# A change to a kernel

A Trainium2 kernel in Tile. Each change is traced through the code before it is run; then its result is given, and at the end why.

## The inputs

From the reference program:

~~~python
kernel_name = 'mk_adaln_d1_jaxref_r4_99c1df'
~~~

The reference program's inputs, by name, type and shape:

~~~text
L0_attn_u: float32 [16, 1024, 256]
L0_attn_log_A: float32 [256]
L0_attn_W_B: float32 [256, 256]
L0_attn_b_B: float32 [256]
L0_attn_W_C: float32 [256, 256]
L0_attn_b_C: float32 [256]
L0_attn_W_D: float32 [256, 256]
L0_attn_b_D: float32 [256]
L0_attn_log_dt: float32 [1]
L0_ffn_W_fc: float32 [1024, 256]
L0_ffn_W_proj: float32 [256, 1024]
L0_c: float32 [16, 256]
L0_wmod: float32 [256, 1536]
~~~

## The kernel

This version passes the check below.

~~~python
from contextlib import ExitStack
import numpy as np
import concourse.bass as bass
import concourse.tile as tile
from concourse import mybir
from concourse._compat import with_exitstack
from concourse.masks import make_identity
F32 = mybir.dt.float32
F32R = mybir.dt.float32r
AF = mybir.ActivationFunctionType
ALU = mybir.AluOpType
PSUM = bass.MemoryType.PSUM
P = 128
D = 256
KD = D // P
FF = 1024
KF = FF // P
NB = 16
T = 1024
TT = 512
SUB = TT // P
TILES = NB * T // TT
EPS = 1e-5
HIDB = 4
OB = 4
BETA, THRESHOLD, STEPS = 0.9, 1.0, 5
def spikes(y):
    one, mem, count = np.float32(THRESHOLD), np.float32(0), 0
    for _ in range(STEPS):
        reset = np.float32(mem - one > 0)
        mem = np.float32(np.float32(np.float32(BETA) * mem) + y) - reset * one
        count += int(mem - one > 0)
    return count
def spike_levels():
    levels = []
    for k in range(1, STEPS + 1):
        lo, hi = 0, int(np.float32(4.0).view(np.int32))
        while hi - lo > 1:
            mid = (lo + hi) // 2
            if spikes(np.int32(mid).view(np.float32)) < k:
                lo = mid
            else:
                hi = mid
        levels.append(float(np.int32(lo).view(np.float32)))
    return levels
class InOrder:
    def __init__(self, tc, engine):
        self.tc, self.engine = tc, engine
    def __getattr__(self, name):
        issue = getattr(self.engine, name)
        def issue_in_order(*args, **kwargs):
            return self.tc.keep_in_program_order(issue(*args, **kwargs))
        return issue_in_order
@with_exitstack
def adaln_kernel(ctx: ExitStack, tc: tile.TileContext, x, xq, w_bT, w_cT, w_dT, w_fcT, w_projT, cols,
                 wmod, out):
    nc = tc.nc
    V, S, PE, G, Q = (InOrder(tc, e) for e in (nc.vector, nc.scalar, nc.tensor, nc.gpsimd, nc.sync))
    levels = spike_levels()
    const = ctx.enter_context(tc.tile_pool(name="const", bufs=1))
    dram = ctx.enter_context(tc.tile_pool(name="dram", bufs=1, space=bass.MemoryType.DRAM))
    io = ctx.enter_context(tc.tile_pool(name="io", bufs=2))
    work = ctx.enter_context(tc.tile_pool(name="work", bufs=2))
    small = ctx.enter_context(tc.tile_pool(name="small", bufs=4))
    ps_f = ctx.enter_context(tc.tile_pool(name="ps_f", bufs=4, space=PSUM))
    ps_y = ctx.enter_context(tc.tile_pool(name="ps_y", bufs=2, space=PSUM))
    ps_p = ctx.enter_context(tc.tile_pool(name="ps_p", bufs=2, space=PSUM))
    def split(hi, lo, src, E=V):
        S.activation(hi, src, AF.Copy)
        E.tensor_tensor(lo, src, hi.bitcast(F32), ALU.subtract)
    xts, xqs = {}, {}
    def load(t):
        if t >= TILES:
            return
        xts[t] = io.tile([P, KD, TT], F32, tag="x", name=f"x_{t}", bufs=2)
        Q.dma_start(out=xts[t], in_=x[t])
    def load_q(t):
        if t >= TILES:
            return
        xqs[t] = io.tile([P, SUB, D], F32, tag="xq", name=f"xq_{t}", bufs=2)
        Q.dma_start(out=xqs[t], in_=xq[t])
    col = const.tile([P, KD * NB + 4 * KD + 1], F32, name="col")
    Q.dma_start(out=col, in_=cols)
    cs = col[:, 0:KD * NB].rearrange("p (k b) -> p k b", k=KD)
    la, bb, bc, bd = (col[:, KD * (NB + n):KD * (NB + n + 1)] for n in range(4))
    ldt = col[:, KD * (NB + 4):]
    wm1 = work.tile([P, KD, 3 * D], F32, tag="hid", name="wm1", bufs=HIDB)
    wm2 = work.tile([P, KD, 3 * D], F32, tag="hid", name="wm2", bufs=HIDB)
    wm_v = wmod.rearrange("(k p) n -> p k n", p=P)
    load_q(0)
    Q.dma_start(out=wm1[:, :, 0:D], in_=wm_v[:, :, 0:D])
    fb, fcm, fd = (work.tile([P, KD, D], F32, tag="relu", name=n, bufs=3) for n in ("fb", "fc", "fd"))
    Q.dma_start(out=fb, in_=w_bT.rearrange("(k p) n -> p k n", p=P))
    Q.dma_start(out=wm1[:, :, D:2 * D], in_=wm_v[:, :, D:2 * D])
    Q.dma_start(out=fd, in_=w_dT.rearrange("(k p) n -> p k n", p=P))
    Q.dma_start(out=wm1[:, :, 2 * D:], in_=wm_v[:, :, 2 * D:3 * D])
    Q.dma_start(out=fcm, in_=w_cT.rearrange("(k p) n -> p k n", p=P))
    load_q(1)
    load(0)
    Q.dma_start(out=wm2, in_=wm_v[:, :, 3 * D:])
    ff = work.tile([P, KD, FF], F32, tag="hid", name="ff", bufs=HIDB)
    Q.dma_start(out=ff, in_=w_fcT.rearrange("(k p) n -> p k n", p=P))
    load_q(2)
    load(1)
    load_q(3)
    ident = const.tile([P, P], F32, name="ident")
    make_identity(nc, ident)
    wb = const.tile([P, 2, KD, D], F32R, name="wb")
    wc = const.tile([P, 2, KD, D], F32R, name="wc")
    wd = const.tile([P, 2, KD, D], F32R, name="wd")
    wf = const.tile([P, 2, KD, FF], F32R, name="wf")
    wp = const.tile([P, 2, KF, D], F32R, name="wp")
    bias_b = const.tile([P, KD, NB], F32, name="bias_b")
    bias_f = const.tile([P, KF, NB], F32, name="bias_f")
    s1 = const.tile([P, KD, NB], F32, name="s1")
    s2 = const.tile([P, KD, NB], F32, name="s2")
    sa = const.tile([P, KD, NB], F32, name="sa")
    sb = const.tile([P, KD, NB], F32, name="sb")
    ga = const.tile([P, KD, NB], F32, name="ga")
    gac = const.tile([P, KD, NB], F32, name="gac")
    gb = const.tile([P, KD, NB], F32, name="gb")
    sil = const.tile([P, KD, NB], F32, name="sil")
    edt = const.tile([P, 1], F32, name="edt")
    ea = const.tile([P, KD], F32, name="ea")
    z = const.tile([P, KD], F32, name="z")
    abar = const.tile([P, KD], F32, name="abar")
    def silu_c():
        S.activation(sil, cs, AF.Exp, scale=-1.0)
        S.activation(edt, ldt, AF.Exp)
        S.activation(ea, la, AF.Exp)
        V.tensor_scalar(sil, sil, 1.0, None, ALU.add)
        V.reciprocal(sil, sil)
        V.tensor_tensor(sil, sil, cs, ALU.mult)
    def decay_steps():
        yield V.tensor_scalar(z, ea, edt, -1.0, ALU.mult, ALU.mult)
        yield V.tensor_scalar(z, z, -104.0, 1.0 / 256, ALU.max, ALU.mult)
        factor, r = 1.0, z
        for n in range(9, 1, -1):
            factor *= n
            yield V.scalar_tensor_tensor(abar, r, factor, z, ALU.add, ALU.mult)
            r = abar
        yield V.tensor_scalar(abar, abar, 1.0 / factor, None, ALU.mult)
        for _ in range(8):
            yield V.scalar_tensor_tensor(abar, abar, 2.0, abar, ALU.add, ALU.mult)
        yield V.tensor_scalar(abar, abar, 1.0, None, ALU.add)
    steps = decay_steps()
    def decay(n):
        for _ in range(n):
            next(steps, None)
    def columns(wm, which, name):
        ps = ps_f.tile([P, KD, NB], F32, tag="ps_f", name=f"ps_{name}")
        for m in range(KD):
            at = which * D + m * P
            for k in range(KD):
                PE.matmul(ps[:, m], lhsT=wm[:, k, at:at + P], rhs=sil[:, k], start=k == 0, stop=k == KD - 1)
        return ps
    def clipped(ps, dst, up, factor):
        S.activation(up, ps, AF.Abs)
        V.tensor_scalar(up, up, 0.25, factor, ALU.max, ALU.mult)
        V.tensor_scalar(dst, ps, 0.0, 2.0, ALU.is_ge, ALU.mult)
        V.scalar_tensor_tensor(dst, dst, -1.0, up, ALU.add, ALU.mult)
    PASSES = ((0, 0), (1, 0), (0, 1))
    def products(ps, w, v, first, last, stationary_w, passes=PASSES, shared=False):
        for n, (i, j) in enumerate(passes):
            for k in range(2):
                a, c = w(i, k), v(j, k)
                PE.matmul(ps, lhsT=a if stationary_w else c, rhs=c if stationary_w else a,
                          start=first and n == 0 and k == 0, stop=last and n == len(passes) - 1 and k == 1,
                          skip_group_check=shared)
    norms = {}
    class Norm:
        pass
    def blocks_of(x):
        return lambda s: x[:, s]
    def moments(key, src, between=lambda: None, blocks=range(SUB)):
        if key not in norms:
            n = norms[key] = Norm()
            n.sts = [small.tile([P, 6], F32, tag=f"st{s}{key[0]}", name=f"st_{key}_{s}", bufs=2)
                     for s in range(SUB)]
        for s in blocks:
            V.bn_stats(norms[key].sts[s], src(s))
            between()
    def aggregate(key):
        n = norms[key]
        n.mv = small.tile([P, SUB, 2], F32, tag="mv", name=f"mv_{key}")
        for s in range(SUB):
            V.bn_aggr(n.mv[:, s], n.sts[s])
    def root_in(key, E):
        n = norms[key]
        n.v = small.tile([P, SUB], F32, tag="v", name=f"v_{key}")
        n.m = small.tile([P, SUB], F32, tag="m", name=f"m_{key}")
        E.tensor_scalar(n.v, n.mv[:, :, 1], EPS, 1.0, ALU.add, ALU.mult)
        E.tensor_scalar(n.m, n.mv[:, :, 0], -1.0, 1.0, ALU.mult, ALU.mult)
    def root(key):
        n = norms[key]
        n.q = small.tile([P, SUB], F32, tag="q", name=f"q_{key}")
        S.activation(n.q, n.v, AF.Sqrt)
    def root_inverse(key):
        q = norms[key].q
        V.reciprocal(q, q)
    def newton(key, E, between=lambda: None):
        n = norms[key]
        n.e = small.tile([P, SUB], F32, tag="e", name=f"e_{key}")
        n.r = small.tile([P, SUB], F32, tag="r", name=f"r_{key}")
        E.tensor_tensor(n.e, n.q, n.q, ALU.mult)
        between()
        E.tensor_tensor(n.e, n.e, n.v, ALU.mult)
        between()
        E.tensor_scalar(n.e, n.e, -0.5, 1.5, ALU.mult, ALU.add)
        between()
        E.tensor_tensor(n.r, n.q, n.e, ALU.mult)
        between()
        E.tensor_tensor(n.m, n.m, n.r, ALU.mult)
    def root_in_v(key):
        n = norms[key]
        n.v = small.tile([P, SUB], F32, tag="v", name=f"v_{key}")
        V.tensor_scalar(n.v, n.mv[:, :, 1], EPS, 1.0, ALU.add, ALU.mult)
    def newton_v(key, between=lambda: None):
        n = norms[key]
        n.e, n.r, n.m = (small.tile([P, SUB], F32, tag=tag, name=f"{tag}_{key}") for tag in "erm")
        V.reciprocal(n.q, n.q)
        between()
        V.tensor_tensor(n.e, n.q, n.q, ALU.mult)
        between()
        V.scalar_tensor_tensor(n.e, n.e, -0.5, n.v, ALU.mult, ALU.mult)
        between()
        V.scalar_tensor_tensor(n.r, n.e, 1.5, n.q, ALU.add, ALU.mult)
        between()
        V.scalar_tensor_tensor(n.m, n.mv[:, :, 0], -1.0, n.r, ALU.mult, ALU.mult)
    def normalise(key, src):
        n = norms.pop(key)
        xn = work.tile([P, SUB, D], F32, tag="xn", name=f"xn_{key}", bufs=3)
        for s in range(SUB):
            dst, at = xn[:, s], src(s)
            if len(at.shape) == 3:
                dst = dst.rearrange("p (m f r) -> p f m r", m=KD, r=32)
                at = at.rearrange("p f (m r) -> p f m r", m=KD)
            S.activation(dst, at, AF.Identity, bias=n.m[:, s:s + 1], scale=n.r[:, s:s + 1])
        xns[key] = xn
    def normalise_by(key, src, engines):
        n = norms.pop(key)
        xn = work.tile([P, SUB, D], F32, tag="xn", name=f"xn_{key}", bufs=3)
        for s, E in enumerate(engines):
            if E is S:
                S.activation(xn[:, s], src(s), AF.Identity, bias=n.m[:, s:s + 1], scale=n.r[:, s:s + 1])
            else:
                E.tensor_scalar(xn[:, s], src(s), n.r[:, s:s + 1], n.m[:, s:s + 1], ALU.mult, ALU.add)
        xns[key] = xn
    def hop(key):
        w = work.tile([P, D // 32, SUB, 32], F32, tag="xn", name=f"w_{key}", bufs=3)
        V.transpose(w.rearrange("p j s u -> p s j u"),
                    xns.pop(key).rearrange("p s (j r) -> p s j r", r=32))
        d = dram.tile([D, TT], F32, tag=f"hop_{key[0]}", name=f"hop_{key}", bufs=2)
        dv = d.rearrange("(j r) (q c) -> q r j c", r=32, q=P // 32)
        for q in range(P // 32):
            Q.dma_start(out=dv[q], in_=w[32 * q:32 * q + 32].rearrange("r j s u -> r j (s u)"))
        v = work.tile([P, KD, TT], F32, tag="turned", name=f"v_{key}", bufs=3)
        Q.dma_start(out=v, in_=d.rearrange("(k p) t -> p k t", p=P))
        vs[key] = v
    def hop_back(t):
        w = work.tile([P, P // 32, SUB, KD, 32], F32, tag="xn", name=f"w_x{t}", bufs=3)
        V.transpose(w.rearrange("p q s m r -> p m (q s) r"),
                    x1s[t].rearrange("p m (j u) -> p m j u", u=32))
        d = dram.tile([P, SUB * D], F32, tag="hop_x", name=f"hop_x{t}", bufs=2)
        dv = d.rearrange("(q u) (f c) -> f u q c", u=32, f=P // 32)
        for f in range(P // 32):
            Q.dma_start(out=dv[f], in_=w[32 * f:32 * f + 32].rearrange("u q s m r -> u q (s m r)"))
        v = work.tile([P, P // 32, SUB, KD * 32], F32, tag="xm", name=f"xm_{t}", bufs=1)
        Q.dma_start(out=v.rearrange("p f s c -> p (f s c)"), in_=d)
        xms[t] = lambda s: v[:, :, s]
    def scale_of(key):
        t = int(key[1:])
        return (s1 if key[0] == "a" else s2)[:, :, t // 2:t // 2 + 1]
    def scaled_hi(key, src):
        hs[key] = work.tile([P, 2, KD, TT], F32R, tag="h", name=f"h_{key}", bufs=3)
        scale = scale_of(key)
        for k in range(KD):
            S.activation(hs[key][:, 0, k], src(k), AF.Identity, scale=scale[:, k])
    def scaled_lo(key, src):
        h, scale = hs[key], scale_of(key)
        for k in range(KD):
            V.scalar_tensor_tensor(h[:, 1, k], src(k), scale[:, k], h[:, 0, k].bitcast(F32),
                                   ALU.mult, ALU.subtract)
    def turned_hi(key):
        scaled_hi(key, lambda k: vs[key][:, k])
    def turned_lo(key):
        scaled_lo(key, lambda k: vs[key][:, k])
        vs.pop(key)
    pts = {}
    def transpose(key, pool=ps_f, tag="ps_f"):
        xn = xns.pop(key)
        for k in range(KD):
            ps = pts[key, k] = pool.tile([P, TT], F32, tag=tag, name=f"pt_{key}_{k}")
            for s in range(SUB):
                dst = ps[:, s * P:(s + 1) * P]
                if key[0] == "a":
                    dst = ps.rearrange("p (q s u) -> p s q u", s=SUB, u=32)[:, s]
                PE.transpose(dst, xn[:, s, k * P:(k + 1) * P], ident)
    def transpose_back(t, pool, tag):
        pm = [pool.tile([P, 2, D], F32, tag=tag, name=f"pm_{t}_{g}") for g in range(2)]
        for m in range(KD):
            for s in range(SUB):
                PE.transpose(pm[s // 2][:, s % 2, m * P:(m + 1) * P], x1s[t][:, m, s * P:(s + 1) * P], ident)
        xms[t] = lambda s: pm[s // 2][:, s % 2]
    ys, vs, xns, hs, xss, xsps, x1s, xms, relus, hids, accs, outs = ({} for _ in range(12))
    pbs = {}
    def state_input(t):
        h = hs[f"a{t}"]
        for m in range(KD):
            ps = pbs[t, m] = ps_f.tile([P, TT], F32, tag="ps_f", name=f"pb_{t}_{m}")
            products(ps, lambda i, k: wb[:, i, k, m * P:(m + 1) * P], lambda j, k: h[:, j, k], True, True, True)
    bus = {}
    def state_bias(t, blocks=range(KD)):
        b = t // 2
        for m in blocks:
            bu = bus[t, m] = work.tile([P, TT], F32, tag="bu", name=f"bu_{t}_{m}")
            S.activation(bu, pbs.pop((t, m)), AF.Identity, bias=bias_b[:, m, b:b + 1])
    def state_scan(t, blocks=range(KD)):
        if t not in xss:
            xss[t] = work.tile([P, KD, TT], F32, tag="xs", name=f"xs_{t}")
        for m in blocks:
            V.tensor_tensor_scan(xss[t][:, m], abar[:, m:m + 1].to_broadcast([P, TT]), bus.pop((t, m)),
                                 xss[t - 1][:, m, TT - 1:TT] if t % 2 else 0.0, ALU.mult, ALU.add)
    def state_hi(t, blocks=slice(0, KD)):
        if t not in xsps:
            xsps[t] = work.tile([P, 2, KD, TT], F32R, tag="xsp", name=f"xsp_{t}", bufs=1)
        S.activation(xsps[t][:, 0, blocks], xss[t][:, blocks], AF.Copy)
    def state_lo(t, blocks=slice(0, KD)):
        V.tensor_tensor(xsps[t][:, 1, blocks], xss[t][:, blocks], xsps[t][:, 0, blocks].bitcast(F32),
                        ALU.subtract)
    def mix_part(t, w, v, first, last):
        for passes in (PASSES[:2], PASSES[2:]):
            for m in range(KD):
                products(ys[t, m], lambda i, k: w[:, i, k, m * P:(m + 1) * P], lambda j, k: v[:, j, k],
                         first and passes[0] == PASSES[0], last and passes[0] != PASSES[0], True, passes, True)
    def mix_h(t):
        for m in range(KD):
            ys[t, m] = ps_y.tile([P, TT], F32, tag="ps_y", name=f"py_{t}_{m}")
        mix_part(t, wd, hs[f"a{t}"], True, False)
    def mix_xs(t):
        mix_part(t, wc, xsps[t], False, True)
    def x1_tile(t):
        x1s[t] = work.tile([P, KD, TT], F32, tag="x1", name=f"x1_{t}", bufs=4)
        return x1s[t]
    def mix_out_late(t):
        b, x1 = t // 2, x1_tile(t)
        for m in range(KD):
            S.activation(x1[:, m], ys.pop((t, m)), AF.Identity, bias=gac[:, m, b:b + 1], scale=ga[:, m, b:b + 1])
        for m in range(KD):
            V.tensor_tensor(x1[:, m], x1[:, m], xts[t][:, m], ALU.add)
    def residual(t):
        b = t // 2
        for m in range(KD):
            G.tensor_scalar(xts[t][:, m], xts[t][:, m], gac[:, m, b:b + 1], None, ALU.add)
    def mix_out(t):
        b, x1 = t // 2, x1_tile(t)
        for m in range(KD):
            V.scalar_tensor_tensor(x1[:, m], ys.pop((t, m)), ga[:, m, b:b + 1], xts[t][:, m], ALU.mult, ALU.add)
    def expand_begin(t, pair):
        b, h2 = t // 2, hs[f"b{t}"]
        a = relus[t, pair] = work.tile([P, 2, TT], F32, tag="relu", name=f"a_{t}_{pair}", bufs=3)
        ps = [ps_f.tile([P, TT], F32, tag="ps_f", name=f"pf_{t}_{2 * pair + j}") for j in range(2)]
        for j in range(2):
            m = 2 * pair + j
            products(ps[j], lambda i, k: wf[:, i, k, m * P:(m + 1) * P], lambda i, k: h2[:, i, k], True, True, True)
        def rest(part):
            if part == 0:
                for j in range(2):
                    S.activation(a[:, j], ps[j], AF.Relu, bias=bias_f[:, 2 * pair + j, b:b + 1])
            elif part == 1:
                S.activation(a, a, AF.Square)
            else:
                hid = hids[t, pair] = work.tile([P, 2, 2, TT], F32R, tag="hid", name=f"hid_{t}_{pair}", bufs=HIDB)
                S.activation(hid[:, 0], a, AF.Copy)
        return rest
    def expand(t, pair):
        rest = expand_begin(t, pair)
        for part in range(3):
            rest(part)
    def hidden_lo(t, pair):
        hid = hids[t, pair]
        V.tensor_tensor(hid[:, 1], relus.pop((t, pair)), hid[:, 0].bitcast(F32), ALU.subtract)
    def contract_part(acc, hid, pair, m, cols, passes=PASSES, first=True):
        at = slice(m * P, (m + 1) * P)
        products(acc, lambda i, k: wp[:, i, 2 * pair + k, at], lambda i, k: hid[:, i, k, cols],
                 first and pair == 0 and passes[0] == PASSES[0], pair == KF // 2 - 1 and passes[-1] == PASSES[-1], True,
                 passes, True)
    def contract(t, pair):
        for passes in (PASSES[:2], PASSES[2:]):
            for m in range(KD):
                if (t, m) not in accs:
                    accs[t, m] = ps_p.tile([P, TT], F32, tag="ps_p", name=f"pp_{t}_{m}")
                contract_part(accs[t, m], hids[t, pair], pair, m, slice(None), passes)
    def spike(t, ps, at, between=lambda: None):
        o = outs[t, at] = work.tile(list(ps.shape), F32, tag="o", name=f"o_{t}", bufs=OB)
        V.tensor_scalar(o, ps, levels[0], None, ALU.is_gt)
        for n, level in enumerate(levels[1:]):
            V.scalar_tensor_tensor(o, ps, level, o, ALU.is_gt, ALU.add)
            if n == 0:
                between()
    def gated(t, at):
        b, m, o = t // 2, at[0], outs[t, at]
        S.activation(o, o, AF.Copy, scale=gb[:, m, b:b + 1])
    def output(t, at, E=G):
        b, (m, c) = t // 2, at
        o = outs.pop((t, at))
        cols = slice(c, c + o.shape[-1])
        if E is G:
            G.tensor_tensor(o, o, x1s[t][:, m, cols], ALU.add)
        else:
            V.scalar_tensor_tensor(o, o, gb[:, m, b:b + 1], x1s[t][:, m, cols], ALU.mult, ALU.add)
        Q.dma_start(out=out[t, :, m, cols], in_=o)
    def last_tile(t):
        b, h2 = t // 2, hs[f"b{t}"]
        half = TT // 2
        hid = [work.tile([P, 2, 2, TT], F32R, tag="hid", name=f"hid_{t}_{pair}", bufs=HIDB)
               for pair in range(KF // 2)]
        def expand_half(g, pair):
            a = work.tile([P, 2, half], F32, tag="relu", name=f"a_{t}_{pair}_{g}", bufs=3)
            at = slice(g * half, (g + 1) * half)
            for j in range(2):
                m = 2 * pair + j
                ps = ps_f.tile([P, half], F32, tag="ps_f", name=f"pf_{t}_{m}_{g}")
                products(ps, lambda i, k: wf[:, i, k, m * P:(m + 1) * P], lambda i, k: h2[:, i, k, at],
                         True, True, True)
                S.activation(a[:, j], ps, AF.Relu, bias=bias_f[:, m, b:b + 1])
            S.activation(a, a, AF.Square)
            split(hid[pair][:, 0, :, at], hid[pair][:, 1, :, at], a)
        acc = ps_p.tile([P, KD, half], F32, tag="ps_p", name=f"pp_{t}_0")
        for pair in range(KF // 2):
            expand_half(0, pair)
            if pair < 2:
                output(t - 2, (pair, 0))
        for g in range(2):
            expand_half(1, g)
            gated(t - 1, (g, 0))
            output(t - 1, (g, 0))
            for pair in (2 * g, 2 * g + 1):
                for m in range(KD):
                    contract_part(acc[:, m], hid[pair], pair, m, slice(0, half), first=m == 0)
        spike(t, acc, (slice(0, KD), 0))
        for pair in (2, 3):
            expand_half(1, pair)
        o = outs[t, (slice(0, KD), 0)]
        for m in range(KD):
            S.activation(o[:, m], o[:, m], AF.Copy, scale=gb[:, m, b:b + 1])
        output(t, (slice(0, KD), 0))
        late = {}
        for m in range(KD):
            late[m] = ps_y.tile([P, half], F32, tag="ps_y", name=f"pp_{t}_{m}_1")
        for m, pairs in ((0, (0, 1)), (1, (0, 1)), (0, (2, 3)), (1, (2, 3))):
            for pair in pairs:
                contract_part(late[m], hid[pair], pair, m, slice(half, TT))
            if 3 in pairs:
                spike(t, late[m], (m, half))
                if m == 0:
                    gated(t, (m, half))
                output(t, (m, half), G if m == 0 else V)
    def halves(w, wt, n, at):
        S.activation(w[:, 0, n, at], wt[:, n, at], AF.Copy)
    def halves_lo(w, wt, n, at, E):
        E.tensor_tensor(w[:, 1, n, at], wt[:, n, at], w[:, 0, n, at].bitcast(F32), ALU.subtract)
    def fc(pair):
        return slice(None), slice(2 * pair * P, (2 * pair + 2) * P)
    def proj(pair):
        return slice(2 * pair, 2 * pair + 2), slice(None)
    zero = work.tile([P, TT], F32, tag="turned", name="zero", bufs=3)
    V.memset(zero, 0.0)
    ps_zero = ps_y.tile([P, TT], F32, tag="ps_y", name="ps_zero")
    def run_idle(n):
        PE.matmul(ps_zero[:, 0:n], lhsT=zero[:, 0:P], rhs=zero[:, 0:n], start=True, stop=True)
    for _ in range(2):
        run_idle(TT)
    silu_c()
    S.activation(sa[:, 0, 0:1], edt, AF.Sqrt)
    ps_sa = columns(wm1, 0, "sa")
    decay(6)
    moments("a0", blocks_of(xqs[0]), between=lambda: decay(1))
    aggregate("a0")
    root_in_v("a0")
    root("a0")
    S.activation(sa, ps_sa, AF.Copy)
    decay(1)
    ps_ca = columns(wm1, 1, "ca")
    ps_bb = ps_p.tile([P, KD, NB], F32, tag="ps_p", name="ps_bb")
    for m in range(KD):
        for k in range(KD):
            PE.matmul(ps_bb[:, m], lhsT=fb[:, k, m * P:(m + 1) * P], rhs=sa[:, k],
                      start=k == 0, stop=k == KD - 1)
    S.activation(wb[:, 0], fb, AF.Identity, scale=edt)
    S.activation(wd[:, 0], fd, AF.Copy)
    newton_v("a0", lambda: decay(1))
    normalise_by("a0", blocks_of(xqs[0]), (V, S, V, S))
    V.tensor_scalar(s1, ps_ca, 1.0, None, ALU.add)
    V.scalar_tensor_tensor(wb[:, 1], fb, edt, wb[:, 0].bitcast(F32), ALU.mult, ALU.subtract)
    transpose("a0")
    decay(2)
    for m in range(KD):
        V.tensor_scalar(bias_b[:, m], ps_bb[:, m], bb[:, m:m + 1], edt, ALU.add, ALU.mult)
    decay(8)
    scaled_hi("a0", lambda k: pts["a0", k])
    scaled_lo("a0", lambda k: pts["a0", k])
    V.tensor_tensor(wd[:, 1], fd, wd[:, 0].bitcast(F32), ALU.subtract)
    S.activation(wc[:, 0], fcm, AF.Copy)
    state_input(0)
    state_bias(0)
    state_scan(0, (0,))
    mix_h(0)
    ps_ga = columns(wm1, 2, "ga")
    ps_bd = ps_p.tile([P, KD, NB], F32, tag="ps_p", name="ps_bd")
    for m in range(KD):
        for k in range(KD):
            PE.matmul(ps_bd[:, m], lhsT=fd[:, k, m * P:(m + 1) * P], rhs=sa[:, k],
                      start=k == 0, stop=k == KD - 1)
    state_hi(0, slice(0, 1))
    state_scan(0, (1,))
    state_lo(0, slice(0, 1))
    V.tensor_tensor(wc[:, 1], fcm, wc[:, 0].bitcast(F32), ALU.subtract)
    state_hi(0, slice(1, 2))
    clipped(ps_ga, ga, gac, 1.0)
    for m in range(KD):
        V.tensor_scalar(gac[:, m], ps_bd[:, m], bc[:, m:m + 1], bd[:, m:m + 1], ALU.add, ALU.add)
    V.tensor_tensor(gac, gac, ga, ALU.mult)
    state_lo(0, slice(1, 2))
    mix_xs(0)
    ps_cb = columns(wm2, 1, "cb")
    ps_sb = columns(wm2, 0, "sb")
    mix_out_late(0)
    S.activation(sb, ps_sb, AF.Copy)
    moments("a1", blocks_of(xqs[1]))
    transpose_back(0, ps_p, "ps_p")
    moments("b0", xms[0])
    aggregate("b0")
    root_in_v("b0")
    root("b0")
    halves(wf, ff, *fc(0))
    newton_v("b0")
    V.tensor_scalar(s2, ps_cb, 1.0, None, ALU.add)
    normalise_by("b0", xms[0], (V, S, V, S))
    halves_lo(wf, ff, *fc(0), V)
    clipped(columns(wm2, 2, "gb"), gb, sil, 1.0 / STEPS)
    ps_bf = ps_f.tile([P, KF, NB], F32, tag="ps_f", name="ps_bf")
    def shift_f(*blocks):
        for m in blocks:
            for k in range(KD):
                PE.matmul(ps_bf[:, m], lhsT=ff[:, k, m * P:(m + 1) * P], rhs=sb[:, k],
                          start=k == 0, stop=k == KD - 1)
    shift_f(0, 1, 2, 3, 4, 5, 6)
    transpose("b0")
    shift_f(7)
    halves(wf, ff, *fc(1))
    halves_lo(wf, ff, *fc(1), G)
    scaled_hi("b0", lambda k: pts["b0", k])
    scaled_lo("b0", lambda k: pts["b0", k])
    V.tensor_copy(bias_f, ps_bf)
    aggregate("a1")
    root_in_v("a1")
    halves(wf, ff, *fc(2))
    root("a1")
    newton_v("a1")
    fp = work.tile([P, KF, D], F32, tag="hid", name="fp", bufs=HIDB)
    Q.dma_start(out=fp, in_=w_projT.rearrange("(k p) n -> p k n", p=P))
    load(2)
    def first_period():
        r0 = expand_begin(0, 0)
        r0(0)
        r0(1)
        normalise_by("a1", blocks_of(xqs[1]), (V, S, V, S))
        halves_lo(wf, ff, *fc(2), G)
        r1 = expand_begin(0, 1)
        r1(0)
        moments("a2", blocks_of(xqs[2]))
        aggregate("a2")
        root_in_v("a2")
        transpose("a1", ps_p, "ps_p")
        scaled_hi("a1", lambda k: pts["a1", k])
        scaled_lo("a1", lambda k: pts["a1", k])
        r2 = expand_begin(0, 2)
        root("a2")
        newton_v("a2")
        r0(2)
        r1(1)
        hidden_lo(0, 0)
        halves(wp, fp, *proj(0))
        halves_lo(wp, fp, *proj(0), V)
        state_input(1)
        state_bias(1)
        state_scan(1)
        r1(2)
        normalise("a2", blocks_of(xqs[2]))
        hop("a2")
        load_q(4)
        mix_h(1)
        state_hi(1)
        state_lo(1)
        hidden_lo(0, 1)
        r2(0)
        r2(1)
        contract(0, 0)
        halves(wp, fp, *proj(1))
        halves_lo(wp, fp, *proj(1), V)
        halves(wf, ff, *fc(3))
        r2(2)
        moments("a3", blocks_of(xqs[3]))
        mix_xs(1)
        mix_out_late(1)
        residual(2)
        aggregate("a3")
        root_in_v("a3")
        root("a3")
        newton_v("a3")
        halves_lo(wf, ff, *fc(3), V)
        turned_hi("a2")
        turned_lo("a2")
        hidden_lo(0, 2)
        contract(0, 1)
        normalise("a3", blocks_of(xqs[3]))
        hop("a3")
        load_q(5)
        transpose_back(1, ps_f, "ps_f")
        for pair in (2, 3):
            halves(wp, fp, *proj(pair))
            halves_lo(wp, fp, *proj(pair), G)
        state_input(2)
        state_bias(2)
        state_scan(2)
        moments("b1", xms[1])
        aggregate("b1")
        root_in_v("b1")
        root("b1")
        newton_v("b1")
        mix_h(2)
        normalise("b1", xms[1])
        state_hi(2)
        state_lo(2)
        turned_hi("a3")
        turned_lo("a3")
        r3 = expand_begin(0, 3)
        for part in range(3):
            r3(part)
        moments("a4", blocks_of(xqs[4]))
        aggregate("a4")
        root_in_v("a4")
        root("a4")
        newton_v("a4")
        hidden_lo(0, 3)
        contract(0, 2)
        transpose("b1")
        mix_xs(2)
        mix_out(2)
        load(3)
        hop_back(2)
        normalise("a4", blocks_of(xqs[4]))
        hop("a4")
        state_input(3)
        state_bias(3)
        scaled_hi("b1", lambda k: pts["b1", k])
        scaled_lo("b1", lambda k: pts["b1", k])
        state_scan(3)
        state_hi(3)
        state_lo(3)
        contract(0, 3)
        mix_h(3)
    def period(t):
        one, two, three, four = (t + n < TILES for n in range(1, 5))
        b1, a3, a4 = f"b{t + 1}", f"a{t + 3}", f"a{t + 4}"
        load(t + 3)
        load_q(t + 5)
        spike(t - 1, accs.pop((t - 1, 0)), (0, 0))
        if one:
            moments(b1, xms[t + 1])
            aggregate(b1)
            root_in_v(b1)
        if t > 1:
            for m in range(KD):
                output(t - 2, (m, 0))
        if two:
            residual(t + 2)
        expand(t, 0)
        if one:
            root(b1)
        spike(t - 1, accs.pop((t - 1, 1)), (1, 0), lambda: one and newton_v(b1))
        expand(t, 1)
        if one:
            normalise(b1, xms[t + 1])
        hidden_lo(t, 0)
        hidden_lo(t, 1)
        if one:
            hop(b1)
        if four:
            moments(a4, blocks_of(xqs[t + 4]))
        if two:
            mix_xs(t + 2)
            mix_out(t + 2)
        if three:
            turned_hi(a3)
        expand(t, 2)
        if four:
            aggregate(a4)
            root_in(a4, G)
        if three:
            turned_lo(a3)
        if two:
            hop_back(t + 2)
        contract(t, 0)
        if four:
            root(a4)
            root_inverse(a4)
            newton(a4, G)
        hidden_lo(t, 2)
        contract(t, 1)
        expand(t, 3)
        hidden_lo(t, 3)
        if three:
            state_input(t + 3)
            state_bias(t + 3)
            state_scan(t + 3)
        if one:
            turned_hi(b1)
            turned_lo(b1)
        if four:
            normalise(a4, blocks_of(xqs[t + 4]))
            hop(a4)
        contract(t, 2)
        if three:
            state_hi(t + 3)
            state_lo(t + 3)
            mix_h(t + 3)
        for m in range(KD):
            gated(t - 1, (m, 0))
        contract(t, 3)
    first_period()
    for t in range(1, TILES - 1):
        period(t)
    t = TILES - 2
    for m in range(KD):
        spike(t, accs.pop((t, m)), (m, 0))
    last_tile(TILES - 1)
_INS = ["x", "xq", "w_bT", "w_cT", "w_dT", "w_fcT", "w_projT", "cols", "wmod"]
def kernel(L0_attn_u, L0_attn_log_A, L0_attn_W_B, L0_attn_b_B, L0_attn_W_C, L0_attn_b_C, L0_attn_W_D,
           L0_attn_b_D, L0_attn_log_dt, L0_ffn_W_fc, L0_ffn_W_proj, L0_c, L0_wmod):
    import concourse.bacc as bacc
    from concourse.bass_utils import run_bass_kernel_spmd
    def rows(v):
        v = np.asarray(v)
        return v.reshape(KD, P, -1).transpose(1, 0, 2).reshape(P, -1)
    laid = {
        "x": np.asarray(L0_attn_u).reshape(TILES, TT, KD, P).transpose(0, 3, 2, 1),
        "xq": np.asarray(L0_attn_u).reshape(TILES, P // 32, SUB, 32, D).transpose(0, 1, 3, 2, 4).reshape(TILES, P, SUB, D),
        "w_bT": np.asarray(L0_attn_W_B).T, "w_cT": np.asarray(L0_attn_W_C).T,
        "w_dT": np.asarray(L0_attn_W_D).T,
        "w_fcT": np.asarray(L0_ffn_W_fc).T, "w_projT": np.asarray(L0_ffn_W_proj).T,
        "cols": np.concatenate([rows(np.asarray(L0_c).T), rows(L0_attn_log_A), rows(L0_attn_b_B),
                                rows(L0_attn_b_C), rows(L0_attn_b_D),
                                np.broadcast_to(np.asarray(L0_attn_log_dt), (P, 1))], axis=1),
        "wmod": L0_wmod,
    }
    nc = bacc.Bacc("TRN2", target_bir_lowering=False, num_devices=1)
    arrays, args = {}, []
    for name in _INS:
        a = np.ascontiguousarray(laid[name])
        arrays[f"in_{name}"] = a
        args.append(nc.dram_tensor(f"in_{name}", a.shape, mybir.dt.from_np(a.dtype), kind="ExternalInput").ap())
    out = nc.dram_tensor("out_0", (TILES, P, KD, TT), F32, kind="ExternalOutput").ap()
    with tile.TileContext(nc) as tc:
        adaln_kernel(tc, *args, out)
    r = run_bass_kernel_spmd(nc, [arrays], core_ids=[0])
    laid_out = np.asarray(r.results[0]["out_0"]).reshape(TILES, P, KD, TT)
    return laid_out.transpose(0, 3, 2, 1).reshape(NB, T, D)
~~~

## The check

Each version is built for the chip and then run in the instruction-level simulator with its race detector on. The run must end, and the outputs must be finite and agree with the reference within bounds. A version can fail by a data race, a semaphore race, a deadlock, NaN or inf, wrong values, a read of memory that it has not written, or a refusal by the build. The simulator fills memory that was never written with NaN and refuses most reads of bytes that still belong to an earlier tile. Tile gives a tile its slot at its first write; tiles of one tag take their slots in the order in which the code first writes them, while other ready work may be reordered; a deadlock over slots is found when the kernel is built. The race detector takes semaphore waits and drains, with what follows from them, as order. Queue order serves between TensorE's matmuls and transposes, except in the row-tile case below; on another engine it does not order a compute instruction's write after an earlier compute instruction's read, whatever the distance. It also counts as data races, when nothing orders them, two engines on one PSUM bank and 32-partition quadrant, reads included; two matmuls from different row tiles of one tiling mode into one bank and quadrant; and two Pool instructions in which different Q7 cores both read or both write the same 16 partitions, the cores being counted from each operand's start partition. A wait on an engine's compute instruction covers its earlier compute instructions. Most reads of SBUF or PSUM bytes last written under another tensor's name are refused, padding included.

## Change 1, to the kernel above

~~~diff
--- before.py
+++ after.py
@@ -79,29 +79,33 @@
             return
         xqs[t] = io.tile([P, SUB, D], F32, tag="xq", name=f"xq_{t}", bufs=2)
         Q.dma_start(out=xqs[t], in_=xq[t])
+    xqs[0] = io.tile([P, SUB, D], F32, tag="xq", name="xq_0", bufs=2)
+    for s in (slice(0, 2), slice(2, 4)):
+        Q.dma_start(out=xqs[0][:, s], in_=xq[0][:, s])
     col = const.tile([P, KD * NB + 4 * KD + 1], F32, name="col")
-    Q.dma_start(out=col, in_=cols)
+    S.dma_start(out=col, in_=cols)
     cs = col[:, 0:KD * NB].rearrange("p (k b) -> p k b", k=KD)
     la, bb, bc, bd = (col[:, KD * (NB + n):KD * (NB + n + 1)] for n in range(4))
     ldt = col[:, KD * (NB + 4):]
     wm1 = work.tile([P, KD, 3 * D], F32, tag="hid", name="wm1", bufs=HIDB)
     wm2 = work.tile([P, KD, 3 * D], F32, tag="hid", name="wm2", bufs=HIDB)
     wm_v = wmod.rearrange("(k p) n -> p k n", p=P)
-    load_q(0)
-    Q.dma_start(out=wm1[:, :, 0:D], in_=wm_v[:, :, 0:D])
+    Q.dma_start(out=wm1[:, :, D:2 * D], in_=wm_v[:, :, D:2 * D])
     fb, fcm, fd = (work.tile([P, KD, D], F32, tag="relu", name=n, bufs=3) for n in ("fb", "fc", "fd"))
     Q.dma_start(out=fb, in_=w_bT.rearrange("(k p) n -> p k n", p=P))
-    Q.dma_start(out=wm1[:, :, D:2 * D], in_=wm_v[:, :, D:2 * D])
+    Q.dma_start(out=wm1[:, :, 0:D], in_=wm_v[:, :, 0:D])
     Q.dma_start(out=fd, in_=w_dT.rearrange("(k p) n -> p k n", p=P))
+    load_q(1)
+    Q.dma_start(out=fcm, in_=w_cT.rearrange("(k p) n -> p k n", p=P))
     Q.dma_start(out=wm1[:, :, 2 * D:], in_=wm_v[:, :, 2 * D:3 * D])
-    Q.dma_start(out=fcm, in_=w_cT.rearrange("(k p) n -> p k n", p=P))
-    load_q(1)
     load(0)
     Q.dma_start(out=wm2, in_=wm_v[:, :, 3 * D:])
     ff = work.tile([P, KD, FF], F32, tag="hid", name="ff", bufs=HIDB)
     Q.dma_start(out=ff, in_=w_fcT.rearrange("(k p) n -> p k n", p=P))
     load_q(2)
     load(1)
+    fp = work.tile([P, KF, D], F32, tag="hid", name="fp", bufs=HIDB)
+    Q.dma_start(out=fp, in_=w_projT.rearrange("(k p) n -> p k n", p=P))
     load_q(3)
     ident = const.tile([P, P], F32, name="ident")
     make_identity(nc, ident)
@@ -468,42 +472,44 @@
     V.memset(zero, 0.0)
     ps_zero = ps_y.tile([P, TT], F32, tag="ps_y", name="ps_zero")
     def run_idle(n):
-        PE.matmul(ps_zero[:, 0:n], lhsT=zero[:, 0:P], rhs=zero[:, 0:n], start=True, stop=True)
-    for _ in range(2):
-        run_idle(TT)
+        for _ in range(n):
+            PE.matmul(ps_zero, lhsT=zero[:, 0:P].bitcast(F32R), rhs=zero.bitcast(F32R), start=True, stop=True)
+    run_idle(9)
     silu_c()
     S.activation(sa[:, 0, 0:1], edt, AF.Sqrt)
+    ps_ca = columns(wm1, 1, "ca")
+    run_idle(3)
     ps_sa = columns(wm1, 0, "sa")
+    run_idle(3)
     decay(6)
     moments("a0", blocks_of(xqs[0]), between=lambda: decay(1))
     aggregate("a0")
     root_in_v("a0")
     root("a0")
+    S.activation(wb[:, 0], fb, AF.Identity, scale=edt)
+    newton_v("a0", lambda: decay(1))
+    normalise_by("a0", blocks_of(xqs[0]), (V, S, V, S))
+    V.tensor_scalar(s1, ps_ca, 1.0, None, ALU.add)
     S.activation(sa, ps_sa, AF.Copy)
-    decay(1)
-    ps_ca = columns(wm1, 1, "ca")
+    V.scalar_tensor_tensor(wb[:, 1], fb, edt, wb[:, 0].bitcast(F32), ALU.mult, ALU.subtract)
+    transpose("a0")
+    decay(2)
     ps_bb = ps_p.tile([P, KD, NB], F32, tag="ps_p", name="ps_bb")
     for m in range(KD):
         for k in range(KD):
             PE.matmul(ps_bb[:, m], lhsT=fb[:, k, m * P:(m + 1) * P], rhs=sa[:, k],
                       start=k == 0, stop=k == KD - 1)
-    S.activation(wb[:, 0], fb, AF.Identity, scale=edt)
-    S.activation(wd[:, 0], fd, AF.Copy)
-    newton_v("a0", lambda: decay(1))
-    normalise_by("a0", blocks_of(xqs[0]), (V, S, V, S))
-    V.tensor_scalar(s1, ps_ca, 1.0, None, ALU.add)
-    V.scalar_tensor_tensor(wb[:, 1], fb, edt, wb[:, 0].bitcast(F32), ALU.mult, ALU.subtract)
-    transpose("a0")
-    decay(2)
+    scaled_hi("a0", lambda k: pts["a0", k])
+    scaled_lo("a0", lambda k: pts["a0", k])
     for m in range(KD):
         V.tensor_scalar(bias_b[:, m], ps_bb[:, m], bb[:, m:m + 1], edt, ALU.add, ALU.mult)
-    decay(8)
-    scaled_hi("a0", lambda k: pts["a0", k])
-    scaled_lo("a0", lambda k: pts["a0", k])
+    decay(20)
+    S.activation(wd[:, 0], fd, AF.Copy)
     V.tensor_tensor(wd[:, 1], fd, wd[:, 0].bitcast(F32), ALU.subtract)
     S.activation(wc[:, 0], fcm, AF.Copy)
     state_input(0)
     state_bias(0)
+    moments("a1", blocks_of(xqs[1]), blocks=(0, 1))
     state_scan(0, (0,))
     mix_h(0)
     ps_ga = columns(wm1, 2, "ga")
@@ -513,143 +519,143 @@
             PE.matmul(ps_bd[:, m], lhsT=fd[:, k, m * P:(m + 1) * P], rhs=sa[:, k],
                       start=k == 0, stop=k == KD - 1)
     state_hi(0, slice(0, 1))
+    moments("a1", blocks_of(xqs[1]), blocks=(2,))
     state_scan(0, (1,))
     state_lo(0, slice(0, 1))
     V.tensor_tensor(wc[:, 1], fcm, wc[:, 0].bitcast(F32), ALU.subtract)
     state_hi(0, slice(1, 2))
+    moments("a1", blocks_of(xqs[1]), blocks=(3,))
+    state_lo(0, slice(1, 2))
+    aggregate("a1")
+    root_in_v("a1")
+    root("a1")
     clipped(ps_ga, ga, gac, 1.0)
     for m in range(KD):
         V.tensor_scalar(gac[:, m], ps_bd[:, m], bc[:, m:m + 1], bd[:, m:m + 1], ALU.add, ALU.add)
     V.tensor_tensor(gac, gac, ga, ALU.mult)
-    state_lo(0, slice(1, 2))
+    newton_v("a1")
+    normalise_by("a1", blocks_of(xqs[1]), (V, S, V, S))
     mix_xs(0)
     ps_cb = columns(wm2, 1, "cb")
     ps_sb = columns(wm2, 0, "sb")
     mix_out_late(0)
     S.activation(sb, ps_sb, AF.Copy)
-    moments("a1", blocks_of(xqs[1]))
+    transpose("a1")
+    scaled_hi("a1", lambda k: pts["a1", k])
     transpose_back(0, ps_p, "ps_p")
     moments("b0", xms[0])
     aggregate("b0")
     root_in_v("b0")
     root("b0")
-    halves(wf, ff, *fc(0))
+    scaled_lo("a1", lambda k: pts["a1", k])
     newton_v("b0")
-    V.tensor_scalar(s2, ps_cb, 1.0, None, ALU.add)
-    normalise_by("b0", xms[0], (V, S, V, S))
-    halves_lo(wf, ff, *fc(0), V)
-    clipped(columns(wm2, 2, "gb"), gb, sil, 1.0 / STEPS)
-    ps_bf = ps_f.tile([P, KF, NB], F32, tag="ps_f", name="ps_bf")
+    ps_gb = columns(wm2, 2, "gb")
+    ps_bf = ps_y.tile([P, KF, NB], F32, tag="ps_y", name="ps_bf")
     def shift_f(*blocks):
         for m in blocks:
             for k in range(KD):
                 PE.matmul(ps_bf[:, m], lhsT=ff[:, k, m * P:(m + 1) * P], rhs=sb[:, k],
                           start=k == 0, stop=k == KD - 1)
-    shift_f(0, 1, 2, 3, 4, 5, 6)
+    shift_f(0, 1, 2, 3)
+    state_input(1)
+    halves(wf, ff, *fc(0))
+    V.tensor_scalar(s2, ps_cb, 1.0, None, ALU.add)
+    normalise_by("b0", xms[0], (V, S, V, S))
+    shift_f(4, 5, 6, 7)
+    state_bias(1)
+    moments("a2", blocks_of(xqs[2]))
+    aggregate("a2")
+    root_in_v("a2")
     transpose("b0")
-    shift_f(7)
+    scaled_hi("b0", lambda k: pts["b0", k])
+    root("a2")
+    halves_lo(wf, ff, *fc(0), V)
+    scaled_lo("b0", lambda k: pts["b0", k])
+    newton_v("a2")
     halves(wf, ff, *fc(1))
+    mix_h(1)
+    V.tensor_copy(bias_f, ps_bf)
     halves_lo(wf, ff, *fc(1), G)
-    scaled_hi("b0", lambda k: pts["b0", k])
-    scaled_lo("b0", lambda k: pts["b0", k])
-    V.tensor_copy(bias_f, ps_bf)
-    aggregate("a1")
-    root_in_v("a1")
-    halves(wf, ff, *fc(2))
-    root("a1")
-    newton_v("a1")
-    fp = work.tile([P, KF, D], F32, tag="hid", name="fp", bufs=HIDB)
-    Q.dma_start(out=fp, in_=w_projT.rearrange("(k p) n -> p k n", p=P))
     load(2)
     def first_period():
         r0 = expand_begin(0, 0)
+        state_scan(1)
+        normalise("a2", blocks_of(xqs[2]))
+        state_hi(1)
+        hop("a2")
+        load_q(4)
+        state_lo(1)
         r0(0)
         r0(1)
-        normalise_by("a1", blocks_of(xqs[1]), (V, S, V, S))
+        clipped(ps_gb, gb, sil, 1.0 / STEPS)
+        moments("a3", blocks_of(xqs[3]))
+        r1 = expand_begin(0, 1)
+        aggregate("a3")
+        root_in_v("a3")
+        halves(wf, ff, *fc(2))
         halves_lo(wf, ff, *fc(2), G)
-        r1 = expand_begin(0, 1)
+        r0(2)
+        root("a3")
+        newton_v("a3")
         r1(0)
-        moments("a2", blocks_of(xqs[2]))
-        aggregate("a2")
-        root_in_v("a2")
-        transpose("a1", ps_p, "ps_p")
-        scaled_hi("a1", lambda k: pts["a1", k])
-        scaled_lo("a1", lambda k: pts["a1", k])
+        mix_xs(1)
+        hidden_lo(0, 0)
+        r1(1)
+        mix_out_late(1)
         r2 = expand_begin(0, 2)
-        root("a2")
-        newton_v("a2")
-        r0(2)
-        r1(1)
-        hidden_lo(0, 0)
+        r1(2)
         halves(wp, fp, *proj(0))
         halves_lo(wp, fp, *proj(0), V)
-        state_input(1)
-        state_bias(1)
-        state_scan(1)
-        r1(2)
-        normalise("a2", blocks_of(xqs[2]))
-        hop("a2")
-        load_q(4)
-        mix_h(1)
-        state_hi(1)
-        state_lo(1)
+        transpose_back(1, ps_f, "ps_f")
         hidden_lo(0, 1)
+        normalise("a3", blocks_of(xqs[3]))
         r2(0)
-        r2(1)
+        moments("b1", xms[1])
         contract(0, 0)
         halves(wp, fp, *proj(1))
         halves_lo(wp, fp, *proj(1), V)
-        halves(wf, ff, *fc(3))
-        r2(2)
-        moments("a3", blocks_of(xqs[3]))
-        mix_xs(1)
-        mix_out_late(1)
-        residual(2)
-        aggregate("a3")
-        root_in_v("a3")
-        root("a3")
-        newton_v("a3")
-        halves_lo(wf, ff, *fc(3), V)
-        turned_hi("a2")
-        turned_lo("a2")
-        hidden_lo(0, 2)
-        contract(0, 1)
-        normalise("a3", blocks_of(xqs[3]))
         hop("a3")
         load_q(5)
-        transpose_back(1, ps_f, "ps_f")
-        for pair in (2, 3):
-            halves(wp, fp, *proj(pair))
-            halves_lo(wp, fp, *proj(pair), G)
-        state_input(2)
-        state_bias(2)
-        state_scan(2)
-        moments("b1", xms[1])
+        halves(wf, ff, *fc(3))
+        halves_lo(wf, ff, *fc(3), V)
+        r2(1)
+        r2(2)
         aggregate("b1")
         root_in_v("b1")
         root("b1")
         newton_v("b1")
+        contract(0, 1)
+        turned_hi("a2")
+        turned_lo("a2")
+        residual(2)
+        hidden_lo(0, 2)
+        normalise("b1", xms[1])
+        state_input(2)
+        state_bias(2)
+        state_scan(2)
+        for pair in (2, 3):
+            halves(wp, fp, *proj(pair))
+            halves_lo(wp, fp, *proj(pair), G)
         mix_h(2)
-        normalise("b1", xms[1])
         state_hi(2)
         state_lo(2)
-        turned_hi("a3")
-        turned_lo("a3")
+        transpose("b1")
         r3 = expand_begin(0, 3)
         for part in range(3):
             r3(part)
+        contract(0, 2)
         moments("a4", blocks_of(xqs[4]))
         aggregate("a4")
         root_in_v("a4")
         root("a4")
         newton_v("a4")
-        hidden_lo(0, 3)
-        contract(0, 2)
-        transpose("b1")
         mix_xs(2)
         mix_out(2)
+        hop_back(2)
+        turned_hi("a3")
+        turned_lo("a3")
+        hidden_lo(0, 3)
         load(3)
-        hop_back(2)
         normalise("a4", blocks_of(xqs[4]))
         hop("a4")
         state_input(3)
~~~

### Trace

1. The hunks, in order.
   - Loads: `xq_0` is filled by two half DMAs. `col` is issued from `S`. The `wm1` slices, `fcm` and `load_q(1)` are reordered. `fp` (tag `hid`) moves up to the loads.
   - Start: `run_idle` takes a count and uses `bitcast(F32R)`, 9 then 3 and 3 matmuls into `ps_zero`. `ps_ca` now precedes `ps_sa`, and `ps_bb`, `wb`, `wd`, `bias_b` and `decay` move.
   - Tile 1 input norm: `moments("a1")` is split over blocks, and normalise, transpose and scaling of `a1` precede `b0`.
   - `ps_bf` moves from `ps_f` to `ps_y`. `ps_gb` is kept until `clipped` in the first period. `state_input(1)`, `state_bias(1)`, `mix_h(1)` and the `a2` statistics move ahead.
   - `first_period` is reordered throughout.

2. `xq_0`: do the halves cover it? Slices `0:2` and `2:4` cover all SUB = 4 blocks, and both go to the tile named `xq_0` that `moments("a0")` and `normalise_by` read. `load_q(0)` has gone, so nothing refills it. `S.dma_start` for `col` is an ACT-queue DMA, which the Trainium skill's DMA page lists as HWDGE. The reads of `cs`, `ldt` and `la` depend on it through the tile. Closed.

3. Tag `hid`, 4 slots. First writes: `wm1`, `wm2`, `ff`, `fp`, then `hid_0_0` to `hid_0_3`.
   - `hid_0_0` at `r0(2)` needs `wm1`, last read by `columns(wm1, 2, "ga")`, much earlier.
   - `hid_0_1` at `r1(2)` needs `wm2`, last read by `columns(wm2, 2, "gb")`, earlier.
   - `hid_0_2` at `r2(2)` needs `ff`, last read by `halves_lo(wf, ff, *fc(3), V)`, which is printed before `r2(1)`.
   - `hid_0_3` needs `fp`, last read by the Pool `halves_lo` of pair 3, before `r3`.
   No slot waits on work behind it, and the slot size is unchanged: 2048 fp32 is the largest tile already.

4. Sync queue order: can an early load block one it needs? `load_q(2)` waits for `xq_0`, freed by `normalise_by("a0")`, whose inputs are `xq_0` and statistics. `load_q(3)` waits for `xq_1`, freed by `normalise_by("a1")`. Before that, V needs `fcm`, `fd`, `fb` and all of `wm1`, each issued earlier. `load(2)` then needs `x_0`, freed by `mix_out_late(0)`, whose weights also precede it. Later, `load_q(4)` follows `normalise("a2")`, `load_q(5)` follows `normalise("a3")`, and `load(3)` follows `mix_out_late(1)`. Closed.

5. `ps_y`, 2 banks: `ps_zero`, `py_0_0`, `py_0_1`, `ps_bf`, `py_1_0`, `py_1_1`. The last `run_idle(3)` precedes `mix_h(0)`, so `ps_zero` is free in time. `ps_bf` gets a bank after `mix_out_late(0)` reads the `py_0` tiles.
   Does `mix_h(1)` deadlock? `py_1_1` needs the bank of `ps_bf`, whose reader `V.tensor_copy(bias_f, ps_bf)` is printed after `mix_h(1)`. On V, ahead of that copy, stand `scaled_lo("b0")`, fed by PE transposes printed before `mix_h(1)`, and `newton_v("a2")`, fed by `root("a2")` on S. Neither needs PE work from `mix_h(1)` on. The order kept is by engine: the original has this shape as well, with `r2(2)` on S taking the slot of `ff` before the V `halves_lo` of `fc(3)` is printed. PE pauses, V copies, PE resumes: no cycle.

6. `ps_f`, 4 banks.
   - `ps_ca`, `ps_sa`, `pt_a0_0`, `pt_a0_1` fill them. `pb_0_0` and `pb_0_1` take the first two after `s1` and the copy to `sa`.
   - `ps_ga` and `ps_cb` take the `pt_a0` banks after `scaled_lo("a0")`. `ps_sb` and `pt_a1_0` take the `pb_0` banks after `state_bias(0)`. `pt_a1_1` takes the bank of `ps_ga` after `clipped`.
   - `ps_gb` takes the bank of `ps_sb` after the copy to `sb`. `pb_1_0` and `pb_1_1` wait for `scaled_lo("a1")`, whose V predecessors need only `transpose_back(0)`, earlier on PE.
   - `pt_b0_0` takes the bank of `ps_cb` after `s2`, and `pt_b0_1` a `pb_1` bank after `state_bias(1)`. One bank is left.
   - `pf_0_0` takes it, and `pf_0_1` follows `scaled_lo("b0")`. `pf_0_2` and `pf_0_3` need two of these: the other `pt_b0` bank, `pf_0_0` and `pf_0_1` (both freed by `r0(0)`), and `ps_gb`.
   - `pm_1` in `transpose_back(1, ps_f, "ps_f")` has the banks freed by `r1(0)`, while `pf_0_4` and `pf_0_5` hold two.
   - `pb_2`, `pt_b1` and `pf_0_6`/`pf_0_7` follow `r2(0)`, `normalise("b1")` and `state_bias(2)`. `pt_b1` then holds two banks while `state_input(3)` takes the others after `r3(0)`.
   The long-lived `ps_gb` leaves enough banks.

7. `ps_p`: `ps_bb`, `ps_bd`, then `pm_0_0`, `pm_0_1`, then the `pp_0` tiles. `bias_b` and `gac` are read out before `transpose_back(0)`, and `normalise_by("b0")` precedes `contract(0, 0)`.

8. `xn`, 3 slots: `xn_a0`, `xn_a1`, `xn_b0`, `xn_a2`, `w_a2`, `xn_a3`, `w_a3`, `xn_b1`, `w_x2`, `xn_a4`, `w_a4`. `w_a3` can take the slot of `xn_a2`, consumed by `hop("a2")`. `xn_b1` needs the `w_a2` DMAs. `w_x2` can take the slot of `xn_b1`, consumed by `transpose("b1")`, if not that of `xn_a3`, consumed by `hop("a3")`. `h`, 3 slots: `h_a0`, `h_a1`, `h_b0`, then `h_a2` after `mix_h(0)` and `h_a3` after `mix_h(1)`; `h_b1` follows `mix_h(2)` or the last expand. `xsp` with one slot: `state_hi(1)` after `mix_xs(0)`, `state_hi(2)` after `mix_xs(1)`. `st0a`, 2 slots: `a2` comes after `aggregate("a0")`.

9. Are values written before use in the new order? `decay` has 2 + 8 + 1 + 8 + 1 = 20 steps; 6 + 4 + 4 + 2, then `decay(20)`, exhausts it before `state_scan(0, (0,))`. `s1` precedes `scaled_hi("a0")`; `sa` precedes `ps_bb`; `bias_b` precedes `state_bias(0)`; `s2` precedes `scaled_hi("b0")`; `bias_f` precedes `r0(0)`. `clipped(ps_gb, gb, sil, ...)` overwrites `sil` only after every `columns` call, and `gb` is first used in `period(1)`. `fc(2)` halves precede `r2`, `fc(3)` precede `r3`, and each `proj` pair precedes its contract. `residual(2)` precedes `mix_out(2)`. The block split of `moments("a1")` covers 0, 1, 2, 3 before `aggregate("a1")`.

10. `run_idle`: are the operands legal? `zero` is fully memset, the output is 512 fp32 in one bank, and `ps_zero` is never read. Its values are zero in either format. The `bitcast(F32R)` of an F32 tile is new; other F32R operands here were written as F32R. The Trainium skill does not say that a producer dtype is required, so no refusal follows from the printed lines. It stays a residue of doubt.

11. PSUM group flags: `shift_f` and `state_input(1)` interleave, but in different banks. Each `ps_bf` column group closes with `stop` before the next begins, so a later `first_mm`, which by the Trainium skill's PSUM page clears bits and not data, leaves finished columns intact.

12. Weighing: no race, stale read or slot cycle was found. The riskiest new access is `py_1_1` taking the bank of `ps_bf` before its copy is printed, closed by `V.tensor_copy(bias_f, ps_bf)` being reachable on V without PE. The F32R bitcast is the remaining small risk of a refusal. The forecast is a pass.

Verdict before the run: it passes the check (chance of passing: 77 in 100).

### Result

The version passed the check.

## Why change 1 passed

A near version deadlocked:

~~~text
DeadlockException: Deadlock detected!
Tile pm_0_1_368 (needed by I-371, InstMatmult from kernel.py::52) is waiting for a slot of tag 'ps_f' of pool 'ps_f' (bufs=4); all of that tag's slots are held by pm_0_0_367, ps_cb_359, pt_a1_0_344, pt_a1_1_349.
If the tiles on a line above must be live at the same time, raise bufs= for their tag or give some of them another tag.
  line 770, in kernel: with tile.TileContext(nc) as tc:
~~~

From that version to this one (the hunks that bear on the fault; 6 others are left out):

~~~diff
--- before.py
+++ after.py
@@ -532,11 +535,13 @@
     V.tensor_tensor(gac, gac, ga, ALU.mult)
     newton_v("a1")
+    normalise_by("a1", blocks_of(xqs[1]), (V, S, V, S))
     mix_xs(0)
-    normalise_by("a1", blocks_of(xqs[1]), (V, S, V, S))
+    ps_cb = columns(wm2, 1, "cb")
+    ps_sb = columns(wm2, 0, "sb")
+    mix_out_late(0)
+    S.activation(sb, ps_sb, AF.Copy)
     transpose("a1")
-    mix_out_late(0)
-    ps_cb = columns(wm2, 1, "cb")
     scaled_hi("a1", lambda k: pts["a1", k])
-    transpose_back(0, ps_f, "ps_f")
+    transpose_back(0, ps_p, "ps_p")
     moments("b0", xms[0])
     aggregate("b0")
@@ -545,14 +550,6 @@
     scaled_lo("a1", lambda k: pts["a1", k])
     newton_v("b0")
-    normalise_by("b0", xms[0], (V, S, V, S))
-    state_input(1)
-    ps_sb = columns(wm2, 0, "sb")
-    S.activation(sb, ps_sb, AF.Copy)
-    halves(wf, ff, *fc(0))
-    halves_lo(wf, ff, *fc(0), G)
-    V.tensor_scalar(s2, ps_cb, 1.0, None, ALU.add)
-    transpose("b0")
     ps_gb = columns(wm2, 2, "gb")
-    ps_bf = ps_p.tile([P, KF, NB], F32, tag="ps_p", name="ps_bf")
+    ps_bf = ps_y.tile([P, KF, NB], F32, tag="ps_y", name="ps_bf")
     def shift_f(*blocks):
         for m in blocks:
~~~

The tightest place is `transpose_back(0, ps_p, "ps_p")`. `InOrder` keeps V in printed order, and `moments("b0", xms[0])` is printed before both `scaled_lo("a1", ...)` and the `s2` read of `ps_cb`. While V waits at those moments for tile 0's transposes, `pt_a1_0`, `pt_a1_1` and `ps_cb` therefore stay live: three of the four `ps_f` banks.

The near version wrote `transpose_back(0, ps_f, "ps_f")`. `pm_0_0` took the fourth bank, and the message names exactly these four holders with `pm_0_1` waiting. PE cannot write `pm_0_1` until V releases a bank, and V cannot reach a release until `pm_0_1` is written. The rule comes from the message and the kernel's program-order wrapper.

In the passing version both `pm` tiles use `ps_p`, whose earlier tiles `ps_bb` and `ps_bd` are read into `bias_b` and `gac` earlier on V. `ps_bf` then goes to `ps_y`, freed by `mix_out_late(0)`, and is emptied by `V.tensor_copy(bias_f, ps_bf)`, whose V predecessors need no later PE work. The kernel before the change already used `ps_p` there, and made its `a1` transposes only in `first_period`.

On a chip. No chip run of this version is shown, and a pass in the simulator leaves that open.

The trace in hindsight. Steps 6 and 7 decided it: `scaled_lo("a1")` is traced to `transpose_back(0)`, and `ps_p` is shown free by then. Step 12 instead names the `ps_bf` bank as riskiest; the near run shows `transpose_back(0)` was the critical spot.

Step 3 is false in "`hid_0_2` at `r2(2)` needs `ff`": `contract(0, 0)`, printed earlier, also frees the slot of `hid_0_0`. Its "`hid_0_3` needs `fp`" fails in the same way, since of the slots of `ff` and `hid_0_0` the one that `hid_0_2` leaves is also free for it. So does step 8's "`xn_b1` needs the `w_a2` DMAs": `hop("a3")`, printed before `normalise("b1")`, frees the slot of `xn_a3` as well. Step 1 is inexact where it has the scaling of `a1` precede `b0`: `scaled_lo("a1", ...)` is printed after `moments("b0", xms[0])`, the order on which the fault turns. Step 5 repeats it for the original ("taking the slot of `ff`"), so that precedent proves nothing; its V-order argument stands alone.

Recounted as right: 20 decay steps, 16 taken before `decay(20)`, 2048 fp32 as largest `hid` tile. The pass settles for this check the F32R `bitcast` doubt of step 10.

To carry over. When a transpose or other PSUM tile is moved ahead of a second one, list the tag's live tiles at that point and check that at least one of them has only readers that, in their engines' kept order, are not printed behind a read of the tile still waiting for a bank, and that neither they nor what is printed ahead of them depends, directly or through another engine, on such a read or on work printed behind the waiting write on its own engine.
